# A change to a kernel

A Trainium2 kernel in raw Bass. Each change is traced through the code before it is run; then its result is given, and at the end why.

## The inputs

From the reference program:

~~~python
kernel_name = 'mk_sandwich_d1_jaxref_r8_4e29d8'
~~~

The reference program's inputs, by name, type and shape:

~~~text
L0_attn_x: float32 [16, 512, 128]
L0_attn_ln_w: float32 [4, 128]
L0_attn_ln_b: float32 [4, 128]
L0_attn_log_dt: float32 [4, 128]
L0_attn_A_re_log: float32 [4, 128, 32]
L0_attn_A_im: float32 [4, 128, 32]
L0_attn_C_re: float32 [4, 128, 32]
L0_attn_C_im: float32 [4, 128, 32]
L0_attn_D_skip: float32 [4, 128]
L0_attn_W_out: float32 [4, 256, 128]
L0_attn_b_out: float32 [4, 256]
L0_ffn_w1: float32 [8, 512, 128]
L0_ffn_w2: float32 [8, 128, 256]
L0_ffn_router_w: float32 [8, 128]
~~~

## The kernel

This version passes the check below. Parts that the changes do not touch are left out, as marked.

~~~python
import concourse.bass as bass
from concourse import mybir
from contextlib import ExitStack
P = 128
NL, H, N = 4, 128, 32
B, L = 16, 512
J = L // P
TILES = J * B
CHUNK = 16
CHUNKS = TILES // CHUNK
PART = 8
NORMS = TILES // PART
QUADS = TILES // 4
DVE_TILES = 1
FIRST_DVE_TILES = 2
NORMS_BEFORE = QUADS * (4 - FIRST_DVE_TILES) + (NL - 1) * QUADS * (4 - DVE_TILES)
# ... lines 17 to 34 stand in the diff
SLOTS = 12
# ... lines 36 to 42 stand in the diff
KPAD = 128
# ... lines 44 to 46 left out
F16 = mybir.dt.float16
# ... lines 48 to 52 left out
AX = mybir.AxisListType
# ... lines 54 to 56 left out
Z_SCALE = 1024.0
K_SCALE = 8192.0
W_SCALE = 256.0
I_SCALE = 16.0
# ... lines 61 to 64 left out
FIRST_NORMS = [(which, c) for which in "xh" for c in range(TILES // CHUNK)]
class Steps:
    def __init__(self, eng, sem, base=0):
        self.eng, self.sem, self.base, self.n = eng, sem, base, 0
    def done(self, ins):
        ins.then_inc(self.sem, 1)
# ... lines 71 to 94 stand in the diff
        def sb(name, shape):
            return ctx.enter_context(nc.sbuf_tensor(name, shape, F32))
        def sem(name):
            return ctx.enter_context(nc.semaphore(name))
        psum = ctx.enter_context(nc.psum_tensor("bank", [P, 8, 512], F32))
        bank = [psum[:, i, :] for i in range(8)]
        hres = sb("hres", [P, TILES, H])
        zbuf = sb("zbuf", [P, TILES * H])
        toep = sb("toep", [P, SLOTS, GROUP, L])
# ... lines 104 to 109 left out
        ybuf = toep[:, WORK_SLOTS:SLOTS].rearrange("p s g (t h) -> p (s g t) h", h=H)
# ... lines 111 to 147 left out
        def gate_of(q):
# ... lines 149 to 154 stand in the diff
            return buf[:, :, :].rearrange("p c t -> p (c t)")[:, quads[0] * 4:(quads[-1] + 1) * 4]
# ... lines 156 to 187 left out
        at = [0]
        def part(n, *dims):
            piece = toep_flat[:, at[0]:at[0] + n]
            at[0] += n
            return piece
        w1_16 = part(E * 2 * I).bitcast(F16).rearrange("p (k e n) -> p k e n", k=2, e=E)
        w2_16 = part(E * 2 * H).bitcast(F16).rearrange("p (e k n) -> p k e n", k=2, e=E)
        stage = [sm[:, :, :].rearrange("p a h -> p (a h)").rearrange("p (e n) -> p e n", e=E // 2),
                 part(E // 2 * 2 * I).rearrange("p (e n) -> p e n", e=E // 2),
                 sm[:, :, :].rearrange("p a h -> p (a h)").rearrange("p (e n) -> p e n", e=E)]
        pair_of = [w1_16[:, :, 0:E // 2], w1_16[:, :, E // 2:E], w2_16]
# ... lines 199 to 206 stand in the diff
        z2T = part(1024).rearrange("p (s n) -> p s n", s=2)
        x_tile = part(RING * 2 * H).rearrange("p (s t h) -> p s t h", s=RING, t=2)
        xT = part(2 * XP).bitcast(F16).rearrange("p (s n) -> p s n", s=2)
        y_tile = part(RING * 2 * H).rearrange("p (s n) -> p s n", s=RING)
        tile_work = glu_work[:].rearrange("p a b n -> p (a b n)").rearrange("p (s n) -> p s n", n=I // P * XP)
        gate_act, inner = tile_work[:, 0:2], tile_work[:, 2:4]
        inner16 = tile_work[:, 4:8].bitcast(F16).rearrange("p s (k n) -> p s k n", k=2)
# ... lines 214 to 234 stand in the diff
        s_x, s_par, s_wts, s_scale = sem("x_loaded"), sem("par_loaded"), sem("weights_loaded"), sem("scale_rows_loaded")
# ... lines 236 to 263 left out
        s_x2, s_z2, s_z2T, s_z2sb = sem("x_reloaded"), sem("z2_ready"), sem("z2T_psum"), sem("z2T_ready")
# ... lines 265 to 267 left out
        s_logits, s_lread, s_mask = sem("logits"), sem("logits_read"), sem("mask_ready")
# ... lines 269 to 275 stand in the diff
        s_yt = [sem(f"expert_y_stored{k}") for k in range(RING)]
# ... lines 277 to 282 stand in the diff
        glu16 = glu_work.rearrange("p a b n -> p (a b n)").bitcast(F16).rearrange("p (s g l k) -> p s g l k", s=2, g=GROUP, k=2)
# ... lines 284 to 290 left out
        def _(sp):
# ... lines 292 to 298 left out
            for k, row_of in ((7, d_skip),):
                for layer in range(NL):
                    sp.dma_start(par[layer * N:(layer + 1) * N, k, :],
                                 bass.AP(row_of.tensor, layer * H, [[0, N], [1, H]])).then_inc(s_scale, 16)
            sp.dma_start(hres[:, :, :], x).then_inc(s_x, 16)
            sp.dma_start(lnb[:, :], ln_b).then_inc(s_wts, 16)
            sp.dma_start(w_cur[:, :], bass.AP(ln_w.tensor, 0, [[0, P], [1, H]])).then_inc(s_w_in, 16)
            sp.dma_start(router_sb[:, :], router).then_inc(s_wts, 16)
            sp.wait_ge(s_const, 1)
            sp.dma_start(kd[:, :, 0:KPAD, :].rearrange("l h k i -> h l (k i)"),
                         zeros.bitcast(F16)).then_inc(s_kz, 16)
# ... lines 310 to 316 stand in the diff
                    sp.wait_ge(s_z, (layer + 1) * QUADS)
                    sp.dma_start(k_row, bass.AP(kd, layer * (H * KROW * 2) + KPAD * 2, [[KROW * 2, P], [1, 2 * L]])
                                 .bitcast(F32)).then_inc(s_k_row, 16)
                    sp.dma_start(wo, bass.AP(w_out.tensor, layer * (2 * H), [[NL * 2 * H, P], [1, 2 * H]])).then_inc(s_wo_in, 16)
                    sp.dma_start(b_rest[0], bass.AP(b_rows.tensor, layer * (2 * H), [[0, 3], [1, 2 * H]])).then_inc(s_brow, 16)
                last_user = g - TOEP_SLOTS if g >= TOEP_SLOTS else max(range(s, GROUPS, TOEP_SLOTS)) - GROUPS
                if SLOTS <= g < SLOTS + 2 and not (isinstance(layer, int) and layer == 0):
                    sp.wait_ge(s_hadd, layer * QUADS)
                    if g == SLOTS:
                        sp.dma_start(w_cur[:, :], bass.AP(ln_w.tensor, layer * H, [[0, P], [1, H]])).then_inc(s_w_in, 16)
                elif g >= TOEP_SLOTS or not (isinstance(layer, int) and layer == 0):
                    sp.wait_ge(s_conv, layer * GROUPS + (GROUPS + last_user + 1))
                first = KPAD - (P - 1)
# ... lines 330 to 359 left out
            sp.dma_start(ybuf[:, :, :], x).then_inc(s_x2, 16)
            sp.wait_ge(s_conv, GROUPS + NL * GROUPS)
            sp.dma_start(stage[1], w1[:, E // 2:E, :]).then_inc(s_ew[1], 16)
# ... lines 363 to 404 stand in the diff
                sp.dma_start(out[:, tiles, :], hres[:, tiles, :]).then_inc(s_out, 16)
            sp.wait_ge(s_out, 16 * len(PIECES))
        @block.gpsimd
        def _(pool):
# ... lines 409 to 418 left out
            for layer in range(NL):
                rows = slice(layer * N, (layer + 1) * N)
# ... lines 421 to 458 left out
            with pool.Fori(0, NL - 1) as layer:
                weigh(layer)
                mp = Steps(pool, s_moment, layer * MOMENT_STEPS)
                for u, quads in enumerate(UNITS):
                    pool.wait_ge(s_bn, layer * TILES + (quads[-1] + 1) * 4)
# ... lines 464 to 467 left out
            nc.gpsimd.iota(rank, pattern=[[-1, E]], base=E, channel_multiplier=0,
                           allow_small_or_imprecise_dtypes=True).then_inc(s_mc, 1)
            nc.gpsimd.iota(tile_no, pattern=[[1, MOST_X]], base=0, channel_multiplier=0,
# ... lines 471 to 477 stand in the diff
            def h_moments(u):
                pool.wait_ge(s_bn, (NL - 1) * TILES + (PAIRS[u][-1] + 1) * 4)
                moments_of(last_layer, PAIRS[u], stats, sums, diff, m2, s_norm_in)
# ... lines 481 to 501 stand in the diff
                            out=y_of(k, t)[:, 0, :], out_offset=None, in_=y_sorted[g][:, :],
                            in_offset=bass.IndirectOffsetOnAxis(ap=slot[:, k, t:t + 1], axis=0)).then_inc(s_gath[i], 16)
            h_moments(0)
            h_moments(1)
            for u in range(2, 6):
# ... lines 507 to 521 stand in the diff
            A = nc.scalar.activation
            act.wait_ge(s_par, 16 * (4 + NL))
            A(sm[:, 0, :], par[:, 1, :], ACT.Exp).then_inc(s_exp1, 1)
            A(sm[:, 2, :], par[:, 0, :], ACT.Exp).then_inc(s_exp1, 1)
            act.wait_ge(s_small, 1)
            A(sm[:, 3, :], sm[:, 1, :], ACT.Tanh, scale=0.5).then_inc(s_exp1, 1)
            for a in range(NA):
                A(p_mag[:, :, a], sm[:, 1, :], ACT.Exp, scale=float(NB * a)).then_inc(s_pmag_done, 1)
# ... lines 530 to 653 left out
            def normalize_h(q):
# ... lines 655 to 658 left out
                for k in range(4):
                    A(unit_bufs[q % len(unit_bufs)][:, k, :], hres[:, q * 4 + k, :], ACT.Identity,
                      scale=rstd_q[:, k:k + 1], bias=shift_q[:, k:k + 1]).then_inc(s_norm, 1)
            def normalize_z2(q):
# ... lines 663 to 667 left out
                for k in range(4):
                    A(ybuf[:, q * 4 + k, :], hres[:, q * 4 + k, :], ACT.Identity,
# ... lines 670 to 675 stand in the diff
                    gelu(q)
# ... lines 677 to 682 left out
                if 4 <= q < QUADS + 4:
# ... lines 684 to 719 stand in the diff
                act.wait_ge(s_last_in, i + 1)
                for t in range(first, first + n):
# ... lines 722 to 725 left out
        def _(pe):
            MM = nc.tensor.matmul
# ... lines 728 to 804 left out
            def z2_transpose(q):
                pe.wait_ge(s_z2, (q + 1) * 4)
                if q >= 1:
                    pe.wait_ge(s_z2sb, q)
                for t in range(4):
# ... lines 810 to 838 stand in the diff
# ... lines 839 to 842 left out
                if q < QUADS:
# ... lines 844 to 906 stand in the diff
            TT, STT, TS = V.tensor_tensor, V.scalar_tensor_tensor, V.tensor_scalar
            dve.sem_inc(s_ksb, 2)
            dve.sem_inc(s_glu, 2)
# ... lines 910 to 1254 left out
            def low_weights(i):
# ... lines 1256 to 1289 stand in the diff
            def token_sums():
                dve.wait_ge(s_lexp, 2)
                st.done(V.tensor_reduce(total.unsqueeze(2), logits, AX.X, ALU.add))
# ... lines 1293 to 1301 stand in the diff
                st.after()
                st.done(TS(n_tiles, n_tiles, ROUND, None, ALU.subtract))
                st.after()
                st.done(V.tensor_tensor_scan(ends, ones8, n_tiles, 0.0, ALU.mult, ALU.add))
                st.after()
                st.done(TT(base, ends, n_tiles, ALU.subtract))
                st.done(TT(past[0:1, 0:xt], tile_no[0:1, 0:xt].unsqueeze(2).to_broadcast([1, xt, E]),
                           ends[0:1].unsqueeze(1).to_broadcast([1, xt, E]), ALU.is_ge))
                st.after()
                st.done(TS(base, base, float(XP), None, ALU.mult))
# ... lines 1312 to 1327 stand in the diff
                    residual(q - 1)
                if q - 1 in WEIGHT_STEPS:
                    low_weights(WEIGHT_STEPS.index(q - 1))
                if 5 <= q < QUADS + 5:
# ... lines 1332 to 1372 stand in the diff
                st.done(TT(m2[:, 0:n], stats[:, 0:n, 2], stats[:, 0:n, 5], ALU.add))
# ... lines 1374 to 1381 left out
            def last_shift(i):
                first, n = PIECES[i]
# ... lines 1384 to 1424 left out
~~~

## The check

Each version is built for the chip and then run in the instruction-level simulator with its race detector on. The run must end, and the outputs must be finite and agree with the reference within bounds. A version can fail by a data race, a semaphore race, a deadlock, NaN or inf, wrong values, a read of memory that it has not written, or a refusal by the build. The simulator fills memory that was never written with NaN and refuses most reads of bytes that still belong to an earlier tile.

## Change 1, to the kernel above

~~~diff
--- before.py
+++ after.py
@@ -17,18 +17,24 @@
 PAIRS = [range(q, q + 2) for q in range(0, QUADS, 2)]
 UNITS = [range(q, q + 2) for q in range(0, QUADS - 2, 2)] + [range(QUADS - 2, QUADS - 1), range(QUADS - 1, QUADS)]
 E, I = 8, 256
-SEGMENTS = tuple(range(c, c + 1) for c in range(CHUNKS))
+CHOICES = ((0, 12), (12, 20), (32, 16), (48, 16))
+LAST_QUADS = [(first + n) // 4 - 1 for first, n in CHOICES]
+CHOICE_OF = [c for c, (_, n) in enumerate(CHOICES) for _ in range(n // 4)]
+MOST_CHOICE = max(n for _, n in CHOICES)
+DENSE = (3,)
+DENSE_CHOICES = [CHOICE_OF[q] for q in DENSE]
+SEGMENTS = ((0, 12), (16, 16), (32, 16), (48, 16))
 SEGS = len(SEGMENTS)
-SEG_OF = [g for g, chunks in enumerate(SEGMENTS) for _ in chunks]
-SEG_TILES = [len(chunks) * CHUNK for chunks in SEGMENTS]
-MOST = max(SEG_TILES)
+MOST = max(n for _, n in SEGMENTS)
 XP = 2 * P
-XTS = [2 * P * tiles // XP + E for tiles in SEG_TILES]
+XTS = [(2 * P * tiles + E * (XP - 1)) // XP for _, tiles in SEGMENTS]
 FIRSTS = [sum(XTS[:g]) for g in range(SEGS)]
 EXPERT_TILES = sum(XTS)
 MOST_X = max(XTS)
 UNROLL = 4
 RING = 4
+DENSE_PAIRS = 2 * len(DENSE)
+DENSE_STEPS = E * DENSE_PAIRS
 NA, NB = 16, 32
 GROUP = 4
 GROUPS = H // GROUP
@@ -36,7 +42,8 @@
 TOEP_SLOTS = SLOTS + 3
 WORK_SLOTS = 8
 Z2_BY_DVE = 2
-PIECES = [(c * CHUNK, CHUNK) for c in range(CHUNKS - 1)] + [(48, 8), (56, 4), (60, 2), (62, 2)]
+GATHERED = [(0, 12), (16, 16), (32, 16), (48, 8), (56, 4), (60, 2), (62, 2)]
+PIECES = [(4 * q, 4) for q in DENSE] + GATHERED
 assert sum(n for _, n in PIECES) == TILES
 WEIGHT_STEPS = (19, 20, 22)
 SUM_GROUP, TURN_GROUP, BIAS_LAG = 5, 9, 11
@@ -71,24 +78,50 @@
         self.n += 1
     def after(self):
         self.eng.wait_ge(self.sem, self.base + self.n)
-def n_at(n):
-    return n if isinstance(n, int) else EXPERT_TILES // 2
 LOOPED = 4
 TURNS = (EXPERT_TILES - 1 - LOOPED) // UNROLL
 LAST_STEPS = LOOPED + TURNS * UNROLL
-def tile_steps(eng, step):
-    def straight(n):
-        step(n, n % RING, lambda o, d: (n + o) // d, n)
-    for n in range(LOOPED):
-        straight(n)
+STEPS = DENSE_STEPS + EXPERT_TILES
+assert DENSE_STEPS % UNROLL == 0 and (EXPERT_TILES - LOOPED) % UNROLL == 0
+DENSE_LOOPED = 2
+class Step:
+    def __init__(self, at, turn=None):
+        self.at, self.turn = at, turn
+    def __add__(self, d):
+        return Step(self.at + d, self.turn)
+    def div(self, base, d, per_turn=UNROLL):
+        there = (self.at - base) // d
+        return there if self.turn is None else self.turn * (per_turn // d) + there
+    def n(self, base=0):
+        return self.div(base, 1)
+    @property
+    def tile(self):
+        return self.n(DENSE_STEPS)
+    @property
+    def dense(self):
+        return 0 <= self.at < DENSE_STEPS
+    @property
+    def is_sorted(self):
+        return DENSE_STEPS <= self.at < STEPS
+def tile_steps(eng, step, dense_loop):
+    n = 0
+    if dense_loop:
+        for n in range(DENSE_LOOPED):
+            step(Step(n))
+        with eng.Fori(0, DENSE_STEPS // UNROLL - 1) as i:
+            for n in range(DENSE_LOOPED, DENSE_LOOPED + UNROLL):
+                step(Step(n, i))
+        n = DENSE_LOOPED + DENSE_STEPS - UNROLL
+    for n in range(n, DENSE_STEPS + LOOPED):
+        step(Step(n))
     with eng.Fori(0, TURNS) as i:
-        for n in range(LOOPED, LOOPED + UNROLL):
-            step(i * UNROLL + n, n % RING, lambda o, d, n=n: i * (UNROLL // d) + (n + o) // d, n)
-    for n in range(LAST_STEPS, EXPERT_TILES + 2):
-        straight(n)
+        for n in range(DENSE_STEPS + LOOPED, DENSE_STEPS + LOOPED + UNROLL):
+            step(Step(n, i))
+    for n in range(DENSE_STEPS + LAST_STEPS, STEPS + 2):
+        step(Step(n))
 def build(nc, x, a_re_log, a_im, c_re, c_im, log_dt, d_skip, ln_w, ln_b, w_out, b_rows, w1, w2, router, out):
     kd = nc.dram_tensor("kernels_dram", [NL, H, KROW, 2], F16)
-    z_sorted = [nc.dram_tensor(f"z_sorted{g}", [XTS[g] * XP, H], F32) for g in range(SEGS)]
+    z_sorted = [nc.dram_tensor(f"z_sorted{g}", [(XTS[g] + XTS[g] % 2) * XP, H], F32) for g in range(SEGS)]
     y_sorted = [nc.dram_tensor(f"y_sorted{g}", [XTS[g] * XP, H], F32) for g in range(SEGS)]
     ctx = ExitStack()
     with ctx:
@@ -149,6 +182,8 @@
             return psum[:, q % 2 * 2:q % 2 * 2 + 2, :].rearrange("p b (t n) -> p (b t) n", t=2)[:, :, H:2 * H]
         def value_of(q):
             return psum[:, q % 2 * 2:q % 2 * 2 + 2, :].rearrange("p b (t n) -> p (b t) n", t=2)[:, :, 0:H]
+        def counts_bank(c):
+            return bank[6 + c % 2] if c < CHUNKS - 1 else bank[1]
         def all_tiles(buf):
             return buf[:, :, :].rearrange("p c t -> p (c t)")
         def tiles_of(buf, quads):
@@ -199,8 +234,8 @@
         WE = 2 * I
         w1_row = toep_flat[:, 0:E * WE].bitcast(F16).rearrange("p (k m) -> p k m", k=2)
         w2_row = toep_flat[:, E * WE:E * WE + E * 2 * H].bitcast(F16)
-        equal, left = (part(CHUNK * E).rearrange("p (t e) -> p t e", e=E) for _ in range(2))
-        found = part(CHUNK).rearrange("p (t o) -> p t o", o=1)
+        equal, left = (part(MOST_CHOICE * E).rearrange("p (t e) -> p t e", e=E) for _ in range(2))
+        found = part(MOST_CHOICE).rearrange("p (t o) -> p t o", o=1)
         logits = part(TILES * E).rearrange("p (t e) -> p t e", e=E)
         top = part(2 * TILES).rearrange("p (k t) -> p k t", k=2)
         total = part(TILES)
@@ -214,21 +249,27 @@
         slot = part(2 * TILES).bitcast(U32).rearrange("p (k t) -> p k t", k=2)
         eps_of = part(TILES)
         slot_f = part(2 * MOST).rearrange("p (k t) -> p k t", k=2)
-        hot_of = part(2 * MOST * E).rearrange("p (k t e) -> p k t e", k=2, e=E)
+        hot_of = part(2 * MOST_CHOICE * E).rearrange("p (k t e) -> p k t e", k=2, e=E)
         place = part(MOST * E).rearrange("p (t e) -> p t e", e=E)
         n_tiles, ends, base = (part(E) for _ in range(3))
         past = part(MOST_X * E).rearrange("p (i e) -> p i e", e=E)
         owner_f = part(MOST_X)
         at[0] = -(-at[0] // 4) * 4
         owner_of = part(EXPERT_TILES).bitcast(I32)
-        mask = part(MOST * E // 2).bitcast(BF16).rearrange("p (t e) -> p t e", e=E)
+        mask = part(MOST_CHOICE * E // 2).bitcast(BF16).rearrange("p (t e) -> p t e", e=E)
         below = part(P // 2).bitcast(BF16)
         all_ones = part(P // 2).bitcast(BF16)
+        xT_dense = part(DENSE_PAIRS * XP).bitcast(F16).rearrange("p (s n) -> p s n", s=DENSE_PAIRS)
+        dense_sum = part(4 * len(DENSE) * H).rearrange("p (t h) -> p t h", h=H)
+        dense_lead, dense_gate = (part(4 * len(DENSE) * E).rearrange("p (t e) -> p t e", e=E) for _ in range(2))
         tile_no = part(MOST_X)
         ones8 = part(E)
         rank = part(E)
         assert at[0] <= WORK_SLOTS * GROUP * L, at[0]
         def y_of(k, t, n=1):
+            if t // 4 in DENSE:
+                at_d = DENSE.index(t // 4) * 4 + t % 4
+                return dense_sum[:, at_d:at_d + n, :]
             c, at_c = divmod(t, CHUNK)
             buf, at_t = (z_tok, ybuf)[c // 2], c % 2 * 2 * CHUNK + k * CHUNK + at_c
             return buf[:, at_t:at_t + n, :]
@@ -269,7 +310,7 @@
         s_prefix, s_slots, s_mc = sem("prefix_psum"), sem("slots_ready"), sem("moe_const")
         s_fill = sem("sorted_zeroed")
         s_ew = [sem(f"expert_weights{i}") for i in range(3)]
-        s_scat = [sem(f"scattered{c}") for c in range(CHUNKS)]
+        s_scat = [sem(f"scattered{g}") for g in range(SEGS)]
         s_gath = [sem(f"gathered{i}") for i in range(len(PIECES))]
         s_xt = [sem(f"x_tile_loaded{k}") for k in range(RING)]
         s_whi, s_wlo = sem("weights_high"), sem("weights_low")
@@ -277,6 +318,8 @@
         s_xT, s_xThi, s_xTsb, s_hid, s_silu, s_inner = (sem("xT_psum"), sem("xT_high"), sem("xT_ready"),
                                                         sem("hidden_psum"), sem("silu_done"), sem("inner_ready"))
         s_ihi, s_ilo, s_yps, s_yout = (sem("inner_high"), sem("inner_low"), sem("expert_y_psum"), sem("expert_y_ready"))
+        s_dhi, s_dlow, s_dlead, s_dexp, s_acc = (sem("dense_high"), sem("dense_low"), sem("dense_logits_less_top"),
+                                                 sem("dense_exp"), sem("dense_sums"))
         s_last_in, s_last = sem("last_norm_in"), sem("last_normalized")
         s_h_in, s_h = sem("first_norm_in"), sem("h_ready")
         s_res, s_out = sem("result_ready"), sem("out_stored")
@@ -310,7 +353,7 @@
             for g in range(SEGS):
                 sp.dma_start(z_sorted[g][:, :].rearrange("(p n k) h -> p n (k h)", p=P, k=4),
                              ln_tmp[:, 0:4, :].rearrange("p a h -> p (a h)").unsqueeze(1)
-                             .to_broadcast([P, XTS[g] * XP // P // 4, 4 * H])).then_inc(s_fill, 16)
+                             .to_broadcast([P, (XTS[g] + XTS[g] % 2) * XP // P // 4, 4 * H])).then_inc(s_fill, 16)
             def load_group(layer, g):
                 s = g % TOEP_SLOTS
                 if g == TOEP_SLOTS:
@@ -363,42 +406,25 @@
             sp.wait_ge(s_wlo, 1)
             sp.dma_start(stage[2], w2.rearrange("p e c n -> p e (c n)")).then_inc(s_ew[2], 16)
             def rows(buf, n):
-                return buf[bass.ds(n * XP, XP), :].rearrange("(p t) h -> p (t h)", t=2)
-            def load(g, n, k, transposed):
-                if transposed is not None:
-                    sp.wait_ge(s_xT, transposed)
-                sp.dma_start(x_tile[:, k].rearrange("p t h -> p (t h)"), rows(z_sorted[g], n)).then_inc(s_xt[k], 16)
-            def store(g, n, k):
-                sp.wait_ge(s_yout, n + (FIRSTS[g] + 1))
-                sp.dma_start(rows(y_sorted[g], n), y_tile[:, k, :]).then_inc(s_yt[k], 16)
-            def wait_sorted(g):
-                for c in SEGMENTS[g]:
-                    sp.wait_ge(s_scat[c], 16 * 2 * CHUNK)
+                return buf[n * XP:(n + 1) * XP, :].rearrange("(p t) h -> p (t h)", t=2)
+            def load(n):
+                g = [n >= first for first in FIRSTS].count(True) - 1
+                if n == FIRSTS[g]:
+                    sp.wait_ge(s_scat[g], 16 * 2 * SEGMENTS[g][1])
+                if n >= RING:
+                    sp.wait_ge(s_xT, n - RING + 1)
+                sp.dma_start(x_tile[:, n % RING].rearrange("p t h -> p (t h)"),
+                             rows(z_sorted[g], n - FIRSTS[g])).then_inc(s_xt[n % RING], 16)
+            def store(n):
+                g = [n >= first for first in FIRSTS].count(True) - 1
+                sp.wait_ge(s_yout, n + 1)
+                sp.dma_start(rows(y_sorted[g], n - FIRSTS[g]), y_tile[:, n % RING, :]).then_inc(s_yt[n % RING], 16)
             LAG = 3
-            wait_sorted(0)
-            for k in range(RING):
-                load(0, k, k, None)
-            for g in range(SEGS):
-                first, xt = FIRSTS[g], XTS[g]
-                for n in range(RING):
-                    load(g, n + RING, n, first + n + 1)
-                    if n >= LAG:
-                        store(g, n - LAG, n - LAG)
-                    elif g > 0:
-                        store(g - 1, XTS[g - 1] + n - LAG, (n - LAG) % RING)
-                with sp.Fori(0, xt // RING - 2) as i:
-                    for k in range(RING):
-                        load(g, i * RING + (2 * RING + k), k, i * RING + (first + RING + k + 1))
-                        store(g, i * RING + (RING + k - LAG), (k - LAG) % RING)
-                for k in range(RING):
-                    n = xt - RING + k
-                    if g + 1 < SEGS:
-                        if k == 0:
-                            wait_sorted(g + 1)
-                        load(g + 1, k, k, first + n + 1)
-                    store(g, n - LAG, (k - LAG) % RING)
-            for n in range(XTS[-1] - LAG, XTS[-1]):
-                store(SEGS - 1, n, n % RING)
+            for n in range(EXPERT_TILES + RING + LAG):
+                if n < EXPERT_TILES:
+                    load(n)
+                if n >= RING + LAG:
+                    store(n - RING - LAG)
             for i, (first, n) in enumerate(PIECES):
                 tiles = slice(first, first + n)
                 sp.wait_ge(s_res, i + 1)
@@ -471,7 +497,8 @@
                            allow_small_or_imprecise_dtypes=True).then_inc(s_mc, 1)
             nc.gpsimd.memset(ones8, 1.0).then_inc(s_mc, 1)
             nc.gpsimd.memset(all_ones, 1.0).then_inc(s_mc, 1)
-            pool.wait_ge(s_mc, 4)
+            nc.gpsimd.memset(dense_sum, 0.0).then_inc(s_mc, 1)
+            pool.wait_ge(s_mc, 5)
             nc.gpsimd.affine_select(out=below, in_=all_ones, compare_op=ALU.is_gt, fill=0.0,
                                     base=0, pattern=[[1, P]], channel_multiplier=-1).then_inc(s_mc, 1)
             last_layer = Steps(pool, s_moment, (NL - 1) * MOMENT_STEPS)
@@ -481,21 +508,22 @@
             def z2_moments(u):
                 pool.wait_ge(s_bn2, (PAIRS[u][-1] + 1) * 4)
                 moments_of(last_layer, PAIRS[u], z2_stats, z2_sums, z2_diff, z2_m2, s_z2_in)
-            def scatter(c, which=range(2 * CHUNK)):
-                pool.wait_ge(s_slots, c + 1)
-                if c == 0 and which[0] == 0:
+            def scatter(g, from_dma=0, to_dma=None):
+                first, n = SEGMENTS[g]
+                pool.wait_ge(s_slots, g + 1)
+                if g == 0 and from_dma == 0:
                     pool.wait_ge(s_fill, 16 * SEGS)
-                for i in which:
-                    k, t = i // CHUNK, c * CHUNK + i % CHUNK
+                for i in range(from_dma, 2 * n if to_dma is None else to_dma):
+                    k, t = i // n, first + i % n
                     nc.gpsimd.indirect_dma_start(
-                        out=z_sorted[c][:, :], out_offset=bass.IndirectOffsetOnAxis(ap=slot[:, k, t:t + 1], axis=0),
-                        in_=ybuf[:, t, :], in_offset=None).then_inc(s_scat[c], 16)
+                        out=z_sorted[g][:, :], out_offset=bass.IndirectOffsetOnAxis(ap=slot[:, k, t:t + 1], axis=0),
+                        in_=ybuf[:, t, :], in_offset=None).then_inc(s_scat[g], 16)
             def gather(i):
                 first, n = PIECES[i]
-                g = SEG_OF[first // CHUNK]
-                if first == SEGMENTS[g][0] * CHUNK:
+                g = [first >= start for start, _ in SEGMENTS].count(True) - 1
+                if first == SEGMENTS[g][0]:
                     for m in range(RING):
-                        pool.wait_ge(s_yt[m], 16 * ((FIRSTS[g] + XTS[g]) // RING))
+                        pool.wait_ge(s_yt[m], 16 * len(range(m, FIRSTS[g] + XTS[g], RING)))
                 for k in range(2):
                     for t in range(first, first + n):
                         nc.gpsimd.indirect_dma_start(
@@ -507,15 +535,15 @@
                 h_moments(u)
                 z2_moments(u - 2)
             h_moments(6)
-            scatter(0, range(0, 4))
+            scatter(0, 0, 4)
             h_moments(7)
-            scatter(0, range(4, 32))
-            for c in range(1, CHUNKS):
-                scatter(c)
-            for i, (first, n) in enumerate(PIECES):
-                if first == TILES - CHUNK:
-                    for c in range(CHUNKS):
-                        pool.wait_ge(s_scat[c], 16 * 2 * CHUNK)
+            scatter(0, 4)
+            for g in range(1, SEGS):
+                scatter(g)
+            for i in range(len(DENSE), len(PIECES)):
+                if PIECES[i][0] == SEGMENTS[-1][0]:
+                    for g, (_, n) in enumerate(SEGMENTS):
+                        pool.wait_ge(s_scat[g], 16 * 2 * n)
                 gather(i)
         @block.scalar
         def _(act):
@@ -670,6 +698,11 @@
                       scale=rstd_q[:, k:k + 1], bias=shift_q[:, k:k + 1]).then_inc(s_z2, 1)
             def z2T_copy(q):
                 act.wait_ge(s_z2T, q + 1)
+                if q in DENSE:
+                    pairs = slice(2 * DENSE.index(q), 2 * DENSE.index(q) + 2)
+                    A(xT_dense[:, pairs, 0:XP], bank[4].rearrange("p (s n) -> p s n", s=2), ACT.Copy, scale=2.0 * Z_SCALE).then_inc(s_dhi, 1)
+                if q - 2 in DENSE:
+                    act.wait_ge(s_dlow, DENSE.index(q - 2) + 1)
                 A(z2T[:, q % 2, :], bank[4], ACT.Copy).then_inc(s_z2sb, 1)
             for q in range(QUADS + 10):
                 if q < QUADS:
@@ -684,36 +717,40 @@
                     normalize_h(q - 4)
                 if 9 <= q < QUADS + 9:
                     normalize_z2(q - 9)
+            act.wait_ge(s_dlead, len(DENSE))
+            A(dense_lead, dense_lead, ACT.Exp, scale=2.0).then_inc(s_dexp, 1)
+            def xT_high(n, at):
+                act.wait_ge(s_xT, n + 1)
+                if at >= 2:
+                    act.wait_ge(s_hid, n + DENSE_STEPS - 1)
+                A(xT[:, at % 2, 0:XP], bank[at % 2][:, 0:XP], ACT.Copy, scale=2.0 * Z_SCALE).then_inc(s_xThi, 1)
+            def step(s):
+                k = s.at % 4
+                if s.at < STEPS:
+                    act.wait_ge(s_hid, s.n() + 1)
+                    A(gate_act[:, k % 2, :], bank[2 + k % 2 * 2][:, :], ACT.Silu,
+                      scale=1.0 / (Z_SCALE * W_SCALE)).then_inc(s_silu, 1)
+                done = s + -2
+                if done.is_sorted:
+                    m = done.at % RING
+                    act.wait_ge(s_yps, done.n() + 1)
+                    if done.at >= DENSE_STEPS + RING:
+                        act.wait_ge(s_yt[m], done.div(DENSE_STEPS, RING) * 16)
+                    A(y_tile[:, m, :], bank[6 + m % 2][:, 0:2 * H], ACT.Copy,
+                      scale=1.0 / (I_SCALE * W_SCALE)).then_inc(s_yout, 1)
+                ahead = s + 2
+                if ahead.is_sorted:
+                    xT_high(ahead.tile, ahead.at - DENSE_STEPS)
+                if s.at < STEPS:
+                    if s.dense and s.at >= 4:
+                        act.wait_ge(s_yps, s.n() - 3)
+                    act.wait_ge(s_inner, s.n() + 1)
+                    A(inner16[:, k, 0, :], inner[:, k % 2, :], ACT.Copy,
+                      scale=I_SCALE / (Z_SCALE * W_SCALE)).then_inc(s_ihi, 1)
+            tile_steps(act, step, False)
             act.wait_ge(s_lead, 2)
             A(logits, logits, ACT.Exp, scale=2.0).then_inc(s_lexp, 1)
             A(top[:, 1, :], top[:, 1, :], ACT.Exp, scale=2.0).then_inc(s_lexp, 1)
-            def xT_high(n, k):
-                act.wait_ge(s_xT, n + 1)
-                if not (isinstance(n, int) and n < 2):
-                    act.wait_ge(s_hid, n - 1)
-                A(xT[:, k % 2, 0:XP], bank[k % 2][:, 0:XP], ACT.Copy, scale=2.0 * Z_SCALE).then_inc(s_xThi, 1)
-            def step(n, k, div):
-                if n_at(n) < EXPERT_TILES:
-                    act.wait_ge(s_hid, n + 1)
-                    A(gate_act[:, k % 2, :], bank[2 + k % 2 * 2][:, :], ACT.Silu,
-                      scale=1.0 / (Z_SCALE * W_SCALE)).then_inc(s_silu, 1)
-                if n_at(n) >= 2:
-                    m = (k - 2) % RING
-                    act.wait_ge(s_yps, n - 1)
-                    rounds = div(-2, RING)
-                    if not (isinstance(rounds, int) and rounds < 1):
-                        act.wait_ge(s_yt[m], rounds * 16)
-                    A(y_tile[:, m, :], bank[6 + m % 2][:, 0:2 * H], ACT.Copy,
-                      scale=1.0 / (I_SCALE * W_SCALE)).then_inc(s_yout, 1)
-                if n_at(n) < EXPERT_TILES - 2:
-                    xT_high(n + 2, k + 2)
-                if n_at(n) < EXPERT_TILES:
-                    act.wait_ge(s_inner, n + 1)
-                    A(inner16[:, k % 4, 0, :], inner[:, k % 2, :], ACT.Copy,
-                      scale=I_SCALE / (Z_SCALE * W_SCALE)).then_inc(s_ihi, 1)
-            xT_high(0, 0)
-            xT_high(1, 1)
-            tile_steps(act, lambda n, k, div, _: step(n, k, div))
             for i, (first, n) in enumerate(PIECES):
                 act.wait_ge(s_var, 2 * CHUNKS + i + 1)
                 A(all_tiles(rstd_of)[:, first:first + n], var[:, 0:n], ACT.Sqrt).then_inc(s_root, 1)
@@ -810,29 +847,31 @@
                     last = nc.tensor.transpose(bank[4][:, t * P:(t + 1) * P], ybuf[:, q * 4 + t, :], ident[:, :])
                 last.then_inc(s_z2T, 1)
             def route(q):
-                c = q // 4
+                c = CHOICE_OF[q]
                 pe.wait_ge(s_z2sb, q + 1)
-                if q % 4 == 0 and c > 0:
+                if q * 4 == CHOICES[c][0] and c > 0:
                     pe.wait_ge(s_lread, c)
                 for t in range(4):
-                    at_t = (q % 4 * 4 + t) * E
+                    at_t = (q * 4 + t - CHOICES[c][0]) * E
                     last = MM(bank[5][:, at_t:at_t + E], z2T[:, q % 2, t * P:(t + 1) * P], router_sb[:, :],
                               start=True, stop=True)
-                if q % 4 == 3:
+                if q in LAST_QUADS:
                     last.then_inc(s_logits, 1)
             def count(c):
-                pe.wait_ge(s_mc, 5)
+                pe.wait_ge(s_mc, 6)
                 pe.wait_ge(s_mask, c + 1)
                 if c > 0:
                     pe.wait_ge(s_slots, c)
-                ranks = bank[6 + c % 2][:, 0:CHUNK * E]
-                MM(ranks, below, mask[:, 0:CHUNK].rearrange("p t e -> p (t e)"), start=True, stop=False)
-                for t in range(CHUNK - 1):
+                n = SEGMENTS[c][1]
+                skip = SEGMENTS[c][0] - CHOICES[c][0]
+                ranks = counts_bank(c)[:, 0:n * E]
+                MM(ranks, below, mask[:, skip:skip + n].rearrange("p t e -> p (t e)"), start=True, stop=False)
+                for t in range(n - 1):
                     MM(ranks[:, (t + 1) * E:].rearrange("p (t e) -> p t e", e=E), all_ones,
-                       mask[:, t:t + 1, :].to_broadcast([P, CHUNK - 1 - t, E]), start=False, stop=(t == CHUNK - 2))
-                for t in range(CHUNK):
-                    last = MM(bank[6 + c % 2][:, CHUNK * E:CHUNK * E + E], all_ones, mask[:, t, :],
-                              start=(t == 0), stop=(t == CHUNK - 1))
+                       mask[:, skip + t:skip + t + 1, :].to_broadcast([P, n - 1 - t, E]), start=False, stop=(t == n - 2))
+                for t in range(n):
+                    last = MM(counts_bank(c)[:, n * E:n * E + E], all_ones, mask[:, skip + t, :],
+                              start=(t == 0), stop=(t == n - 1))
                 last.then_inc(s_prefix, 1)
             forward(0)
             for q in range(QUADS + 10):
@@ -844,63 +883,79 @@
                     weights(q)
                 if 10 <= q:
                     route(q - 10)
-                    c, at_c = divmod(q - 14, 4)
-                    if at_c == 0 and c >= 0:
-                        count(c)
-            count(CHUNKS - 1)
+                    for c in range(SEGS - 1):
+                        if q == max(LAST_QUADS[c] + 11, 14):
+                            count(c)
             pe.wait_ge(s_wlo, 3)
-            pe.wait_ge(s_slots, SEGS)
+            pe.wait_ge(s_dlow, len(DENSE))
+            pe.wait_ge(s_lread, CHUNKS)
+            pe.wait_ge(s_z2sb, QUADS)
+            pe.wait_ge(s_slots, SEGS - 1)
             PARTS = ((0, 0), (0, 1), (1, 0))
-            def transpose_in(k, rounds):
-                pe.wait_ge(s_xt[k], rounds * 16)
+            def transpose_in(s):
+                k = s.at % RING
+                if s.at == DENSE_STEPS + 1:
+                    pe.wait_ge(s_slots, SEGS)
+                pe.wait_ge(s_xt[k], (s.div(DENSE_STEPS, RING) + 1) * 16)
                 for t in range(2):
                     last = nc.tensor.transpose(bank[k % 2][:, t * P:(t + 1) * P], x_tile[:, k, t, :], ident[:, :])
                 last.then_inc(s_xT, 1)
             experts = {}
-            def owners(n, at_step, behind, ahead):
+            def owners(s, behind, ahead):
                 _, values = nc.values_load_multi_w_load_instructions(
-                    owner_of[0:1, bass.ds(n - behind, behind + ahead)], engines=(mybir.EngineType.PE,), min_val=0,
+                    owner_of[0:1, bass.ds(s.tile - behind, behind + ahead)], engines=(mybir.EngineType.PE,), min_val=0,
                     max_val=(E - 1) * WE, skip_runtime_bounds_check_because="the owner is the minimum with E - 1, times WE")
                 for j in range(behind + ahead):
-                    experts[at_step - behind + j] = values[j]
-            def step(n, k, div, at_step):
-                in_loop = not isinstance(n, int)
-                if n_at(n) < EXPERT_TILES - 1:
-                    transpose_in((k + 1) % RING, div(1, RING) + 1)
-                if n_at(n) < EXPERT_TILES:
-                    if in_loop and at_step == LOOPED:
-                        owners(n, at_step, LOOPED, UNROLL)
-                    elif at_step == 0:
-                        owners(n, at_step, 0, LOOPED)
-                    elif at_step == LAST_STEPS:
-                        owners(n, at_step, LOOPED, EXPERT_TILES - LAST_STEPS)
-                    e = experts[at_step]
-                    pe.wait_ge(s_xTsb, n + 1)
-                    if in_loop or n >= 2:
-                        pe.wait_ge(s_inner, n - 1)
+                    experts[s.at - behind + j] = values[j]
+            def expert_of(s):
+                return s.div(0, DENSE_PAIRS) * WE if s.dense else experts[s.at]
+            def step(s):
+                k = s.at % 4
+                if (s + 1).is_sorted:
+                    transpose_in(s + 1)
+                if s.at < STEPS:
+                    at_tile = s.at - DENSE_STEPS
+                    if at_tile == 0:
+                        owners(s, 0, LOOPED)
+                    elif at_tile == LOOPED:
+                        owners(s, LOOPED, UNROLL)
+                    elif at_tile == LAST_STEPS:
+                        owners(s, LOOPED, EXPERT_TILES - LAST_STEPS)
+                    e = expert_of(s)
+                    if s.dense:
+                        xT_s = xT_dense[:, s.at % DENSE_PAIRS]
+                    else:
+                        xT_s = xT[:, k % 2]
+                        pe.wait_ge(s_xTsb, s.tile + 1)
+                    if s.at >= 2:
+                        pe.wait_ge(s_inner, s.n() - 1)
                     for piece in range(2 * I // P):
                         out = bank[2 + k % 2 * 2 + piece // 2]
                         for i, (pw, px) in enumerate(PARTS):
                             last = MM(out[:, piece % 2 * XP:(piece % 2 + 1) * XP],
                                       w1_row[:, pw, bass.ds(e + piece * P, P)],
-                                      xT[:, k % 2, px * XP:(px + 1) * XP], start=(i == 0), stop=(i == 2))
+                                      xT_s[:, px * XP:(px + 1) * XP], start=(i == 0), stop=(i == 2))
                     last.then_inc(s_hid, 1)
-                if n_at(n) >= 2:
-                    m = (k - 2) % RING
-                    e = experts[at_step - 2]
-                    pe.wait_ge(s_ilo, n - 1)
-                    if in_loop or n >= 4:
-                        pe.wait_ge(s_yout, n - 3)
+                done = s + -2
+                if done.at >= 0:
+                    m = done.at % 4
+                    e = expert_of(done)
+                    pe.wait_ge(s_ilo, done.n() + 1)
+                    if done.at < DENSE_STEPS + 2:
+                        pe.wait_ge(s_acc, done.n() + 3)
+                    else:
+                        pe.wait_ge(s_yout, done.tile - 1)
                     for t in range(2):
                         for piece in range(I // P):
                             for i, (px, pw) in enumerate(PARTS):
                                 at_tok = piece * XP + t * P
-                                last = MM(bank[6 + m % 2][:, t * H:(t + 1) * H], inner16[:, m % 4, px, at_tok:at_tok + P],
+                                last = MM(bank[6 + m % 2][:, t * H:(t + 1) * H], inner16[:, m, px, at_tok:at_tok + P],
                                           w2_row[:, bass.ds(e + (pw * 2 + piece) * H, H)],
                                           start=(piece == 0 and i == 0), stop=(piece == 1 and i == 2))
                     last.then_inc(s_yps, 1)
-            transpose_in(0, 1)
-            tile_steps(pe, step)
+                if s.at == 1:
+                    count(CHUNKS - 1)
+            tile_steps(pe, step, True)
         @block.vector
         def _(dve):
             V = nc.vector
@@ -1256,34 +1311,52 @@
                 dve.wait_ge(s_whi, i + 1)
                 STT(pair_of[i][:, 1], stage[i], W_SCALE, pair_of[i][:, 0], ALU.mult, ALU.subtract).then_inc(s_wlo, 1)
             def choose(c):
-                tiles = slice(c * CHUNK, (c + 1) * CHUNK)
+                first, n = CHOICES[c]
+                tiles = slice(first, first + n)
                 def wide(v):
-                    return v.to_broadcast([P, CHUNK, E])
+                    return v.to_broadcast([P, n, E])
                 if c == 0:
-                    dve.wait_ge(s_mc, 5)
+                    dve.wait_ge(s_mc, 6)
                 dve.wait_ge(s_logits, c + 1)
-                V.tensor_copy(logits[:, tiles, :], bank[5][:, 0:CHUNK * E].rearrange("p (t e) -> p t e", e=E)).then_inc(s_lread, 1)
+                V.tensor_copy(logits[:, tiles, :], bank[5][:, 0:n * E].rearrange("p (t e) -> p t e", e=E)).then_inc(s_lread, 1)
                 dve.wait_ge(s_lread, c + 1)
                 values = logits[:, tiles, :]
                 if c > 0:
                     dve.wait_ge(s_prefix, c)
+                equal_c, found_c = equal[:, 0:n], found[:, 0:n]
                 for k in range(2):
-                    best, hot = top[:, k, tiles].unsqueeze(2), hot_of[:, k, 0:CHUNK]
+                    best, hot = top[:, k, tiles].unsqueeze(2), hot_of[:, k, 0:n]
                     st.done(V.tensor_reduce(best, values, AX.X, ALU.max))
                     st.after()
-                    st.done(TT(equal, values, wide(best), ALU.is_equal))
+                    st.done(TT(equal_c, values, wide(best), ALU.is_equal))
                     st.after()
-                    st.done(TT(equal, equal, rank.unsqueeze(1).to_broadcast([P, CHUNK, E]), ALU.mult))
+                    st.done(TT(equal_c, equal_c, rank.unsqueeze(1).to_broadcast([P, n, E]), ALU.mult))
                     st.after()
-                    st.done(V.tensor_reduce(found, equal, AX.X, ALU.max))
+                    st.done(V.tensor_reduce(found_c, equal_c, AX.X, ALU.max))
                     st.after()
-                    st.done(TT(hot, equal, wide(found), ALU.is_equal))
+                    st.done(TT(hot, equal_c, wide(found_c), ALU.is_equal))
                     st.after()
                     if k == 0:
-                        st.done(STT(left, hot, -1e30, values, ALU.mult, ALU.add))
+                        st.done(STT(left[:, 0:n], hot, -1e30, values, ALU.mult, ALU.add))
                         st.after()
-                        values = left
-                TT(mask[:, 0:CHUNK], hot_of[:, 0, 0:CHUNK], hot_of[:, 1, 0:CHUNK], ALU.add).then_inc(s_mask, 1)
+                        values = left[:, 0:n]
+                TT(mask[:, 0:n], hot_of[:, 0, 0:n], hot_of[:, 1, 0:n], ALU.add).then_inc(s_mask, 1)
+                for d, q in enumerate(DENSE):
+                    if DENSE_CHOICES[d] == c:
+                        quad, quad_d = slice(4 * q, 4 * q + 4), slice(4 * d, 4 * d + 4)
+                        TT(dense_lead[:, quad_d], logits[:, quad, :],
+                           top[:, 0, quad].unsqueeze(2).to_broadcast([P, 4, E]), ALU.subtract).then_inc(s_dlead, 1)
+                        dve.wait_ge(s_mask, c + 1)
+                        st.done(V.tensor_copy(dense_gate[:, quad_d], mask[:, 4 * q - first:4 * q - first + 4]))
+            def dense_low(d):
+                dve.wait_ge(s_z2sb, DENSE[d] + 1)
+                STT(xT_dense[:, 2 * d:2 * d + 2, XP:2 * XP], z2T[:, DENSE[d] % 2, :].rearrange("p (s n) -> p s n", s=2),
+                    2.0 * Z_SCALE, xT_dense[:, 2 * d:2 * d + 2, 0:XP], ALU.mult, ALU.subtract).then_inc(s_dlow, 1)
+            def gates():
+                dve.wait_ge(s_dexp, 1)
+                st.after()
+                st.done(STT(dense_gate, dense_gate, 1.0 / (I_SCALE * W_SCALE), dense_lead, ALU.mult, ALU.mult))
+                st.after()
             def leads():
                 TT(logits, logits, top[:, 0, :].unsqueeze(2).to_broadcast([P, TILES, E]), ALU.subtract).then_inc(s_lead, 1)
                 TT(top[:, 1, :], top[:, 1, :], top[:, 0, :], ALU.subtract).then_inc(s_lead, 1)
@@ -1293,9 +1366,11 @@
                 st.after()
                 st.done(STT(eps_of, total, EPS, total, ALU.mult, ALU.mult))
             def places(g):
-                tiles, xt = SEG_TILES[g], XTS[g]
+                (first, tiles), xt = SEGMENTS[g], XTS[g]
+                skip = first - CHOICES[g][0]
+                hot_g = hot_of[:, :, skip:skip + tiles]
                 dve.wait_ge(s_prefix, g + 1)
-                count = bank[6 + g % 2][:, tiles * E:tiles * E + E]
+                count = counts_bank(g)[:, tiles * E:tiles * E + E]
                 st.done(TS(n_tiles, count, 1.0 / XP, (XP - 1.0) / XP - 0.5 + 0.5 / XP, ALU.mult, ALU.add))
                 st.after()
                 st.done(TS(n_tiles, n_tiles, ROUND, None, ALU.add))
@@ -1312,16 +1387,16 @@
                 st.done(V.tensor_reduce(owner_f[0:1, 0:xt].unsqueeze(2), past[0:1, 0:xt], AX.X, ALU.add))
                 st.after()
                 st.done(TS(owner_of[0:1, FIRSTS[g]:FIRSTS[g] + xt], owner_f[0:1, 0:xt], E - 1.0, float(WE), ALU.min, ALU.mult))
-                ranks = bank[6 + g % 2][:, 0:tiles * E].rearrange("p (t e) -> p t e", e=E)
+                ranks = counts_bank(g)[:, 0:tiles * E].rearrange("p (t e) -> p t e", e=E)
                 st.done(TT(place[:, 0:tiles], ranks, base.unsqueeze(1).to_broadcast([P, tiles, E]), ALU.add))
                 st.after()
                 for k in range(2):
-                    st.done(TT(hot_of[:, k, 0:tiles], hot_of[:, k, 0:tiles], place[:, 0:tiles], ALU.mult))
+                    st.done(TT(hot_g[:, k], hot_g[:, k], place[:, 0:tiles], ALU.mult))
                 st.after()
                 for k in range(2):
-                    st.done(V.tensor_reduce(slot_f[:, k, 0:tiles].unsqueeze(2), hot_of[:, k, 0:tiles], AX.X, ALU.add))
-                st.after()
-                V.tensor_copy(slot[:, :, SEGMENTS[g][0] * CHUNK:SEGMENTS[g][0] * CHUNK + tiles], slot_f[:, :, 0:tiles]).then_inc(s_slots, 1)
+                    st.done(V.tensor_reduce(slot_f[:, k, 0:tiles].unsqueeze(2), hot_g[:, k], AX.X, ALU.add))
+                st.after()
+                V.tensor_copy(slot[:, :, first:first + tiles], slot_f[:, :, 0:tiles]).then_inc(s_slots, 1)
             for q in range(QUADS + 13):
                 if 1 <= q <= QUADS:
                     glu(q - 1)
@@ -1332,41 +1407,58 @@
                     add_x(q - 5)
                     if q - 5 in range(Z2_BY_DVE * 4 + 3, QUADS, 4):
                         z2_moments((q - 5) // 4)
-                c, at_c = divmod(q - 13, 4)
-                if at_c == 0 and 0 <= c < CHUNKS:
-                    choose(c)
-                c, at_c = divmod(q - 15, 4)
-                if at_c == 0 and 0 <= c < CHUNKS:
-                    places(c)
-            leads()
+                if q - 10 in LAST_QUADS:
+                    choose(LAST_QUADS.index(q - 10))
+                if q - 12 in LAST_QUADS[:-1]:
+                    places(LAST_QUADS.index(q - 12))
+                if q - 11 in DENSE:
+                    dense_low(DENSE.index(q - 11))
+            gates()
+            dve.sem_inc(s_acc, 4)
             def xT_low(n, k):
                 dve.wait_ge(s_xThi, n + 1)
                 STT(xT[:, k % 2, XP:2 * XP], bank[k % 2][:, 0:XP], 2.0 * Z_SCALE, xT[:, k % 2, 0:XP], ALU.mult, ALU.subtract).then_inc(s_xTsb, 1)
-            def step(n, k, div):
-                if n_at(n) < EXPERT_TILES - 1:
-                    xT_low(n + 1, k + 1)
-                if 1 <= n_at(n) < EXPERT_TILES + 1:
-                    dve.wait_ge(s_ihi, n)
+            def accumulate(s):
+                e, pair = s.at // DENSE_PAIRS, s.at % DENSE_PAIRS
+                dve.wait_ge(s_yps, s.at + 1)
+                if e > 0:
+                    dve.wait_ge(s_acc, 4 + s.at - DENSE_PAIRS + 1)
+                for t in range(2):
+                    tile = dense_sum[:, 2 * pair + t, :]
+                    last = STT(tile, bank[6 + s.at % 2][:, t * H:(t + 1) * H], dense_gate[:, 2 * pair + t, e:e + 1], tile, ALU.mult, ALU.add)
+                last.then_inc(s_acc, 1)
+            def step(s):
+                k = s.at % 4
+                if (s + 1).is_sorted:
+                    xT_low((s + 1).tile, k + 1)
+                if (s + -3).dense:
+                    accumulate(s + -3)
+                if 1 <= s.at < STEPS + 1:
+                    dve.wait_ge(s_ihi, s.n())
                     STT(inner16[:, (k - 1) % 4, 1, :], inner[:, (k - 1) % 2, :], I_SCALE / (Z_SCALE * W_SCALE),
                         inner16[:, (k - 1) % 4, 0, :], ALU.mult, ALU.subtract).then_inc(s_ilo, 1)
-                if n_at(n) < EXPERT_TILES:
-                    dve.wait_ge(s_silu, n + 1)
-                    if not (isinstance(n, int) and n < 2):
-                        dve.wait_ge(s_ilo, n - 1)
+                if s.at < STEPS:
+                    dve.wait_ge(s_silu, s.n() + 1)
+                    if s.at >= 2:
+                        dve.wait_ge(s_ilo, s.n() - 1)
                     TT(inner[:, k % 2, :], bank[3 + k % 2 * 2][:, :], gate_act[:, k % 2, :], ALU.mult).then_inc(s_inner, 1)
-            xT_low(0, 0)
-            tile_steps(dve, lambda n, k, div, _: step(n, k, div))
-            token_sums()
+                if s.at == DENSE_STEPS - 2:
+                    places(SEGS - 1)
+                    leads()
+            tile_steps(dve, step, False)
             def weighted_sum(i):
                 first, n = PIECES[i]
                 mean_i = all_tiles(mean_of)[:, first:first + n]
-                dve.wait_ge(s_gath[i], 16 * 2 * n)
-                for t in range(first, first + n):
+                if i >= len(DENSE):
+                    dve.wait_ge(s_gath[i], 16 * 2 * n)
+                for t in range(first, first + n) if i >= len(DENSE) else ():
                     y1, y2 = (y_of(k, t)[:, 0, :] for k in range(2))
                     st.done(STT(y1, y2, top[:, 1, t:t + 1], y1, ALU.mult, ALU.add))
                 st.after()
                 for k in range(n):
                     st.done(V.bn_stats(stats[:, k, :], y_of(0, first + k)[:, 0, :]))
+                if i == 0:
+                    token_sums()
                 st.after()
                 st.done(TT(mean_i, stats[:, 0:n, 1], stats[:, 0:n, 4], ALU.add))
                 st.done(TT(diff[:, 0:n], stats[:, 0:n, 1], stats[:, 0:n, 4], ALU.subtract))
~~~

### Trace

1. Hunks in order.
 - Constants: CHOICES, SEGMENTS, XTS, DENSE=(3,), STEPS, PIECES with the dense piece first.
 - `Step`/`tile_steps` replace the `n, k, div` arguments; `z_sorted` rows are rounded to an even tile count.
 - `counts_bank`: banks 6, 7, 6, 1. Work buffers: larger `equal`, `left`, `hot_of`, `mask`; new `xT_dense`, `dense_sum`, `dense_lead`, `dense_gate`.
 - Semaphores s_dhi, s_dlow, s_dlead, s_dexp, s_acc; s_scat per segment.
 - SP: loads and stores fully unrolled. Pool: `dense_sum` memset, s_mc to 6, scatter and gather by segment.
 - ACT: `z2T_copy` also makes dense highs; new `step`. PE: `route`, `count`, `step`. DVE: `choose`, `places`, `dense_low`, `gates`, `accumulate`, `step`, `weighted_sum`.

2. Constants. XTS = (3072+2040)//256 = 19, then (4096+2040)//256 = 23 three times. EXPERT_TILES = 88, FIRSTS = 0, 19, 42, 65, DENSE_STEPS = 16, STEPS = 104, TURNS = 83//4 = 20, LAST_STEPS = 84. Both asserts hold (16%4, 84%4). LAST_QUADS = 2, 7, 11, 15. PIECES sum to 64. The z_sorted rows are 20·256 or 24·256, both divisible by 512, and the fill uses the same rounded counts.

3. Space. w1_16 4096, w2_16 2048, stage 2048, z2T 1024, x_tile 1024, xT 512, y_tile 1024 give 11776. Selection buffers through `total` add 1044 (12820), slot/eps/slot_f 224, hot_of 320, place 128, three E's 24, past 184, owner_f 23 plus 1 of alignment, owner_of 88, mask 80, below/all_ones 128, xT_dense 512, dense_sum 512, lead/gate 64, tile_no and the rest 39. The total is 15147, below 16384. The tail now reaches Toeplitz slot 7; Pool's wait before its memset lies in left-out lines, so that point stays open.

4. s_mc: five increments, wait 5, `affine_select` makes 6. PE and DVE wait 6, so DVE's accumulation sees the zeroed `dense_sum`. Closed.

5. Does routing deadlock? `choose` on DVE runs at q = 12, 17, 21, 25. `count` on PE runs at 14, 18, 22 and at step 1; `places` at 14, 19, 23 and step 14. choose(1) needs s_prefix 1 (PE 14) and s_logits 2 (PE 17). choose(3) needs s_prefix 3 (PE 22). ACT's z2T_copy(5) needs s_dlow 1 from DVE q=14, which needs count(0) at PE 14. Route(4) there needs copy(4) only. No cycle appears in the printed lines.

6. Is `dense_low` ordered after the dense high? It waits s_z2sb ≥ 4, signalled by the later of two ACT instructions. The Trainium skill (PSUM page) says the ScalarE queue is strict FIFO, which concerns the queue; s_dhi itself is never waited. This is a smaller suspicion, not a finding. The slices fit: bank 4 as [P,2,256] into xT_dense[:, 0:2, 0:256].

7. Dense on PE: steps 0, 1, then Fori of 3 turns over 2..5 (actual 2..13), then 14..19. `expert_of` at n=5, turn 2 gives (4+2)·512 = 3072, right for step 13. Accumulators: done d writes bank 6+d%2 after s_acc ≥ d+3, and accumulate(d-2) makes the count 4+d-1 = d+3. The first wait, 3, is met by `dve.sem_inc(s_acc, 4)`. For done 16 and 17 the waits are 19 and 20, after accumulate(14) and accumulate(15). From done 18, `s_yout >= tile - 1` protects the bank; 18 is also the loop's smallest done, so that branch is right on every turn.

8. Bank 1: count(3) runs at PE step 1, after s_mask 4, which follows the last glu on DVE. places(3) reads bank 1 at DVE step 14, and PE's transpose of tile 1 at step 16 waits s_slots 4. Closed. Banks 4 and 5 are protected by s_z2sb 16 and s_lread 4.

9. Crossing into sorted tiles. ACT step 14 waits s_xT 1; PE transposes tile 0 first thing in step 15, which needs nothing later than ACT 13. DVE step 15 takes s_xThi 1. For xT reuse, `n + DENSE_STEPS - 1` is the count after hidden of tile n-2. inner16 at step 16 reuses slot 0; s_hid 17 follows PE's done(13), and done(12) was the reader. Closed.

10. Loop trips of ACT's y store buffer. The lines:
 `done = s + -2`, `if done.at >= DENSE_STEPS + RING: act.wait_ge(s_yt[m], done.div(DENSE_STEPS, RING) * 16)`.
 In the Fori, `step(Step(n, i))` has n = 20..23, and `__add__` keeps `turn` while shifting `at`. So done.at is 18, 19, 20, 21 on every turn, since `at` is a Python number for the loop body. The threshold is 20.
 - done.at = 20, 21 (m = 0, 1): wait emitted with (i+1)·16. Turn 0 is tiles 4 and 5, waiting for the stores of 0 and 1. Right.
 - done.at = 18, 19 (m = 2, 3): the condition is false at build time and no wait is emitted. Turn 0 is tiles 2 and 3, first use, fine. Turn 1 is tiles 6 and 7, which overwrite y_tile slots 2 and 3 still owned by the stores of tiles 2 and 3.
 The removed code waited whenever `rounds` was not an int, so it waited in every loop trip.

11. Does another chain order it? The reader is SP's `sp.dma_start(rows(y_sorted[g], ...), y_tile[:, n % RING, :]).then_inc(s_yt[n % RING], 16)`. Completion shows in s_yt[2] and s_yt[3]. Printed waiters are this ACT line and Pool's gather, whose result comes back only in s_gath, waited after the loop. ACT's waits on s_yt[0] and s_yt[1] cover other DMAs, ahead of tile 6 only the stores of tiles 0 and 1.
 SP issues store(2) after load(9), which waits s_xT ≥ 6. ACT's tile 6 write waits s_hid and s_yps 23. Before that write, neither s_xt nor s_xT carries the completion of store(2) to ACT. So the ACT write of tile 6 and the DMA read of tile 2's y_tile[:, 2] are unordered, and likewise slot 3, through turns 1 to 19. After the loop, done 98 gets its wait again (20·16).

12. Remaining places. SP store(n) after load(n+7) needs s_xT n+4, which PE reaches without store(n): no deadlock. Pool's gather waits `len(range(m, ...))`, matching stores per slot. Dense gates are mask·exp(2·(logit − top))/(I·W), matching the weighted pair sum. `places(SEGS - 1)` uses prefix 4 from PE step 1. `owners` keys 16..23 and 96..103 cover the done steps.

13. Weighing. Nothing printed blocks the build or halts the run first. The missing s_yt waits for m = 2 and 3 in ACT's loop leave an ACT write and an in-flight DMA read of the same SBUF bytes unordered on every schedule, first at sorted tile 6. Wrong values could follow only if the overwrite really lands early. The forecast is a data race on `y_tile`.

Verdict before the run: it fails with a data race (chance of passing: 5 in 100).

### Result

The version failed with a data race.

~~~text
RaceCondition: Single-core race (core 0)
WRITE(toep) without proper synchronization with prior op READ(toep) that updates expert_y_stored2 to 16, but this WRITE only waited on expert_y_stored2 >= 0. The prior op is SDMA packets on HWDGE queue of SP (qSPDynamicHW) engines 0,1,2,3,4,5,6,7,8,9,10,11,12,13,14,15 (#212 on engine 0).
Prior Instruction I-568 :  SP DMACopy wait:S[expert_y_ready]>=3 out=[dt.float32@y_sorted0_set+65536:[[256, 128], [1, 256]]] in=[dt.float32@toep_set+12308:[[24576, 128], [1, 256]]] queue=qSPDynamicHW mode=Copy oob_is_err=True cce_op=AluOpType.bypass single_packet=False ant_dge_precooked=True  update:S[expert_y_stored2]+=16
Current Instruction I-3391 : ACT Activation wait:S[expert_y_psum]>=R[Activation_tmp_3388] out=[dt.float32@toep_set+12308:[[24576, 128], [1, 256]]] in=[dt.float32@bank_set+3072:[[4096, 128], [1, 256]], 0, 0.000244140625, 0] func=ActivationFunctionType.Copy  update:S[expert_y_ready]++1
~~~

## Trying a fix

Trace step 10 found it: I-3391 is ACT's y_tile copy into slot 2, I-568 is SP's store of tile 2 (expert_y_ready >= 3), and expert_y_stored2 is s_yt[2]. The repair must emit the s_yt wait for every done step inside a loop, whatever its base number.

~~~diff
--- before.py
+++ after.py
@@ -735,5 +735,5 @@
                     m = done.at % RING
                     act.wait_ge(s_yps, done.n() + 1)
-                    if done.at >= DENSE_STEPS + RING:
+                    if done.turn is not None or done.at >= DENSE_STEPS + RING:
                         act.wait_ge(s_yt[m], done.div(DENSE_STEPS, RING) * 16)
                     A(y_tile[:, m, :], bank[6 + m % 2][:, 0:2 * H], ACT.Copy,
~~~

In the loop, done.at 18 and 19 now wait for turn * 16: 0 on turn 0, then one store more each turn, exactly the stores before tiles 6, 10 and on. Slots 0 and 1 keep their counts. Store 2 needs only s_xT 6 and s_yout 3, so no cycle forms. No space is added. The other printed at-tests hold on every turn. The remaining risk is a later fault in gathers or final sums that the early stop hid. Chance of passing: 87 in 100.

The patched version passed the check.

The run confirms that the added `s_yt` waits in ACT's loop end the race and cause no deadlock, and that nothing hidden behind it fails this check; the patched version was not run on a chip. The patch cures the fault and keeps the whole change. On turn 0 the two new waits ask for 0, and later turns ask only for the earlier stores of the same slot, so no needed overlap is given up. The printed lines show no second place to mend.

## Why change 1 failed

The rule that decides the case is that a condition on `at` is settled once, while the loop body is built, whereas the count from `div` grows with `turn`. A body position below the limit on turn 0 therefore has no wait on any turn, although its slot is reused from turn 1 on.

Before the change, `if not (isinstance(rounds, int) and rounds < 1)` kept the wait whenever `rounds` was a loop value.

A chip is exposed too: the Trainium skill's DMA page gives the completion semaphore as the author's ordering, and no printed wait carries the store's completion to ACT before the write. Whether bytes are actually corrupted was not run.

The trace in hindsight. The verdict before the run was right, and steps 10 and 11 decided it.

Step 7 holds: PE runs the same sorted loop with `s.at` 20 to 23, so its smallest done is 18, and the limit in `done.at < DENSE_STEPS + 2` is also 18, so every position of the loop body takes the `s_yout` branch on every turn.

Steps 3 and 6 left doubts: the Pool memset over Toeplitz bytes rests on left-out lines, and no printed line waits on `s_dhi`, `s_z2sb` of a later ACT copy standing in for it. The patched version keeps both, and the check accepted them; nothing about the chip follows.

To carry over. When a guard on a wait in a loop body tests a build-time step number, evaluate it for each unrolled position of the body and check that the result is right on every turn, the later ones included, where a buffer's first reuse may fall.
